# A change to a kernel

A Trainium2 kernel in raw Bass. Each change is traced through the code before it is run; then its result is given, and at the end why.

## The inputs

From the reference program:

~~~python
kernel_name = 'mk_early_fusion_d2_tok_img512_r4_581f2e'
~~~

The reference program's inputs, by name, type and shape:

~~~text
x: float32 [32, 3, 112, 112]
txt: float32 [32, 77, 128]
L0_tok_W_patch: float32 [768, 128]
L0_tok_b_patch: float32 [128]
L0_tok_pos_embed: float32 [1, 49, 128]
L0_tok_W_coord: float32 [128, 8]
L0_tok_b_coord: float32 [8]
L0_tok_W_spinor: float32 [128, 4]
L0_tok_b_spinor: float32 [4]
L0_tok_W_embed: float32 [8, 128]
L0_tok_b_embed: float32 [128]
L0_tok_ln_gamma: float32 [128]
L0_tok_ln_beta: float32 [128]
L0_tok_W_out: float32 [128, 128]
L0_tok_b_out: float32 [128]
L0_attn_W_dq: float32 [128, 64]
L0_attn_W_uq: float32 [64, 128]
L0_attn_W_qr: float32 [64, 16]
L0_attn_W_dkv: float32 [128, 85]
L0_attn_W_ukv: float32 [85, 256]
L0_attn_W_kr: float32 [128, 16]
L0_attn_W_o: float32 [128, 128]
L0_attn_q_ln_g: float32 [64]
L0_attn_q_ln_b: float32 [64]
L0_attn_kv_ln_g: float32 [85]
L0_attn_kv_ln_b: float32 [85]
L0_ffn_expert_sel: float32 [32, 128]
L0_ffn_keys: float32 [32, 128, 128]
L0_ffn_values: float32 [32, 128, 128]
L1_attn_w_qkv: float32 [384, 128]
L1_attn_w_agg: float32 [128, 128]
L1_attn_b_agg: float32 [128]
L1_ffn_Wq: float32 [1024, 128]
L1_ffn_bq: float32 [1024]
L1_ffn_keys: float32 [8, 2, 128, 64]
L1_ffn_w_down_embed: float32 [16384, 128]
L1_ffn_w_up_embed: float32 [16384, 128]
~~~

## The kernel

This version passes the check below. Parts that the changes do not touch are left out, as marked.

~~~python
import math
from contextlib import ExitStack
import concourse.bass as bass
import numpy as np
from concourse import mybir
F32 = mybir.dt.float32
BF16 = mybir.dt.bfloat16
U32 = mybir.dt.uint32
I32 = mybir.dt.int32
ALU = mybir.AluOpType
ACT = mybir.ActivationFunctionType
AXX = mybir.AxisListType.X
B, D = 32, 128
PAIRS = B // 2
IMG, PATCH, CH = 112, 16, 3
SIDE = IMG // PATCH
NTOK = SIDE * SIDE
NTXT = 77
S = NTOK + NTXT
KCH = CH * PATCH * PATCH // 128
DC, DS = 8, 4
# ... lines 22 to 32 left out
QUARTERS = 2 * KPT // QK
HK = QK // 2
LANES, HALFTOK = 128, S // 2
# ... lines 36 to 44 stand in the diff
RSQRT_MAGIC = float(0x5F1FFFF9)
RSQRT_STEPS = [(0.703952253, 0.703952253 * 2.38924456), (0.5 * (1 + 3.2e-7), 1.5 * (1 + 3.2e-7))]
# ... lines 47 to 81 stand in the diff
        a_v b_hnT2 b_q a_expsa b_k a_expsb a_pTa a_pTb b_v b_expsa b_expsb b_pTa b_pTb b_oT a_oT
        b_hnT3 b_qha b_qhb b_softmax
# ... lines 84 to 95 stand in the diff
            "w_q": (RQ, 256), "w_k": (RKV, 256), "w_kr": (128, 256), "w_v": (RKV, D), "w_o": (128, D),
            "rope_q": (128, S), "rope_k": (128, S), "mask": (S, S)},
    "moe": {"sel": (128, E0), "iota": (S, E0), "keys": (128, E0 * H0), "values": (128, E0 * D)},
    "at1": {"w_q": (128, 256), "w_k": (128, 256), "w_v": (128, D), "w_o": (128, D), "b_o": (1, D)},
    "pk": {"w_q": (128, PH * 128), "b_q": (128, PH), "keys": (128, PH * NE), "iota": (S, TOPK),
           "lane": (S, LANES), "nth": (S, GCOLS)},
}
def columns(pack):
    at, out = 0, {}
# ... lines 105 to 109 left out
    def __init__(self, sem, per, credit=0):
        self.sem, self.per, self.credit = sem, per, credit
    def at(self, pair, n):
        return pair * self.per + (n + self.credit)
class Chain:
    def __init__(self, steps, pair, start=0, end=None):
        self.steps, self.pair, self.n, self.sem = steps, pair, start, steps.sem
        self.last = steps.per if end is None else end
    def after(self, n):
        self.n += n
        assert self.n <= self.steps.per
        return self.steps.at(self.pair, self.n)
# ... lines 122 to 125 left out
def fusion_program(nc, patches, txt, packs, rows, out):
    ctx = ExitStack()
    with ctx:
        def sb(name, shape, dt=F32):
            return ctx.enter_context(nc.sbuf_tensor("s_" + name, shape, dt))
        def signal(name, per, credit=0):
            return Signal(ctx.enter_context(nc.semaphore(name)), per, credit)
        where, packed = {}, {}
# ... lines 134 to 138 left out
        def W(pack, name):
            return where[pack, name]
        ident = W("tok", "ident")
        posb = sb("posb", [128, NTOK])
        ident16 = sb("ident16", [S, S], BF16)
        mask16 = sb("mask16", [S, S], BF16)
# ... lines 145 to 177 left out
        selidx = sb("selidx", [S, 2, 8], U32)
# ... lines 179 to 184 left out
        i8 = sb("i8", [S, 2, PH, 2, TOPK], U32)
        sums = sb("sums", [S, PH, TOPK, TOPK])
        best = sb("best", [S, 2 * PH, TOPK])
        bpos = sb("bpos", [S, 2 * PH, TOPK], U32)
        place = [sb(f"place{n}", [S, 2 * PH, TOPK], U32) for n in range(2)]
# ... lines 190 to 193 left out
        tail = sb("tail", [S, 2, GCOLS])
        ez = sb("ez", [S, 2 * PH, TOPK])
        esum = sb("esum", [S, 2 * PH, 1])
        wnext = sb("wnext", [S, KPT])
        qnext = sb("qnext", [S, 2, D])
        idx = sb("idx", [LANES, 2, GCOLS], U32)
        ring = sb("ring", [LANES, SLOTS, QK, 2 * D])
        moved_rows = sb("moved_rows", [S, 2, 2 * D])
        wcur = sb("wcur", [S, 2, KPT])
        hcur = sb("hcur", [S, 2, D])
        xd, ga, gb, gu, gt, gv, val = (sb(n, [S, 2, QK]) for n in ("xd", "ga", "gb", "gu", "gt", "gv", "val"))
        yT = sb("yT", [128, 2, S])
        y = sb("y", [S, 2, D])
        ps = ctx.enter_context(nc.psum_tensor("ps", [128, 8, 512], F32))
        qcur = ps[0:S, 6, 0:2 * D].rearrange("p (j d) -> p j d", j=2)
        idx_ps = ps[0:LANES, 6, 3 * D:3 * D + 2 * GCOLS].rearrange("p (j c) -> p j c", j=2)
        def row_of(k, r):
            if r < gathers_of(k):
                return ring[0:S, k % SLOTS, r, :]
            return moved_rows[:, k // (QUARTERS // 2), :]
        HID_BANKS, QH_BANKS = (2, 5), (5, 2, 3, 5)
        def bank(n, rows_, width):
# ... lines 216 to 221 stand in the diff
        txt_in = signal("txt_in", 16)
        xT_mm = signal("xT_mm", 1)
        xT_sb = signal("xT_sb", 1)
# ... lines 225 to 265 left out
        idx_ready = [signal(f"idx_ready{n}", 1) for n in range(2)]
        idxf_sb = signal("idxf_sb", 2)
        idx_mm = signal("idx_mm", 2)
# ... lines 269 to 275 left out
        yT_sb = signal("yT_sb", 2, credit=2)
# ... lines 277 to 294 left out
        def _(pool):
            with pool.Fori(0, PAIRS) as pair:
                for k in range(NQ):
                    if k % HQ == 0:
                        pool.wait_ge(idx_ready[k // HQ].sem, idx_ready[k // HQ].at(pair, 1))
                        pool.sem_inc(passed_pool, 1)
                    pool.wait_ge(up_mm.sem, up_mm.at(pair, k - SLOTS + 1))
                    pool.sem_inc(passed_pool, 1)
                    pool.wait_ge(moved[k % SLOTS].sem, moved[k % SLOTS].at(pair, 2 * 16 * (k // SLOTS)))
                    pool.sem_inc(passed_pool, 1)
# ... lines 305 to 311 left out
        def _(sp):
            def load_patches(pair):
                sp.wait_ge(xT_mm.sem, xT_mm.at(pair, 0))
# ... lines 315 to 317 left out
            def load_txt(pair):
                sp.wait_ge(h1_sb.sem, h1_sb.at(pair, 0))
# ... lines 320 to 322 left out
            def move(pair, k):
                j, n, at = k // HQ, gathers_of(k), (k % HQ) * QK
                if k % HQ == 0:
                    sp.wait_ge(up_mm.sem, up_mm.at(pair - 1, (j + 1) * HQ))
                    sp.sem_inc(passed_sp, 1)
                sp.wait_ge(gathered[k % SLOTS].sem, gathered[k % SLOTS].at(pair, 16 * n * (k // SLOTS + 1)))
                for half in range(2):
                    sp.dma_start(moved_rows[half * HALFTOK + at:half * HALFTOK + at + n, j, :],
                                 ring[S + half:S + half + 1, k % SLOTS, 0:n, :]
                                 ).then_inc(moved[k % SLOTS].sem, 16)
            def store(pair, j):
                sp.wait_ge(y_sb.sem, y_sb.at(pair, j + 1))
                sp.dma_start(out[bass.ds(pair * 2 + j, 1), :, :].rearrange("a s d -> s (a d)"),
# ... lines 336 to 349 left out
                move(pair, HQ + 3)
            sp.sem_inc(stored[0].sem, 16)
# ... lines 352 to 360 stand in the diff
            sp.dma_start(packed["pk"][:, :], packs["pk"]).then_inc(loaded["pk"].sem, 16)
            for pair in (1, 2):
# ... lines 363 to 365 left out
            with sp.Fori(4, PAIRS) as ahead:
# ... lines 367 to 370 left out
            for j in range(2):
                sp.wait_ge(stored[j].sem, stored[j].at(PAIRS - 1, 16))
        @block.tensor
        def _(pe):
            def mm(out_, lhsT, rhs, start=True, stop=True):
                return pe.matmul(out_, lhsT, rhs, start=start, stop=stop)
            def transposes(src, b, rows_=S):
                for j in range(2):
                    last = pe.transpose(ps[0:src.shape[2], b, j * rows_:(j + 1) * rows_], src[:, j, :],
                                        ident[0:rows_, 0:rows_])
# ... lines 381 to 394 stand in the diff
                last.then_inc(cs_mm.sem, 1)
            def a_ck(pair):
                pe.wait_ge(ck_sb.sem, ck_sb.at(pair, 1))
                pe.sem_inc(passed_pe, 1)
                transposes(ck, 4, NTOK).then_inc(ckT_mm.sem, 1)
            def a_enh(pair):
                pe.wait_ge(ckT_sb.sem, ckT_sb.at(pair, 1))
                for j in range(2):
                    o_ = ps[0:NTOK, 4, j * D:(j + 1) * D]
                    mm(o_, xT[:, j, :], ident, True, False)
                    last = mm(o_, ckT[:, j, :], W("tok", "w_emb"), False, True)
                last.then_inc(xenh_mm.sem, 1)
            def a_xnT(pair):
                pe.wait_ge(xn_sb.sem, xn_sb.at(pair, 1))
                pe.sem_inc(passed_pe, 1)
                transposes(xn, 4, NTOK).then_inc(xnT_mm.sem, 1)
            def a_h0(pair):
                pe.wait_ge(xnT_sb.sem, xnT_sb.at(pair, 1))
                for j in range(2):
                    o_ = ps[0:NTOK, 4, j * D:(j + 1) * D]
                    mm(o_, xnT[:, j, :], W("tok", "w_out"), True, False)
                    last = mm(o_, W("tok", "ones")[:, 0:NTOK], W("tok", "b_out"), False, True)
                last.then_inc(h0_mm.sem, 1)
            def a_hnT(pair):
                pe.wait_ge(hnA_sb.sem, hnA_sb.at(pair, 1))
                transposes(hnA, 4).then_inc(hnTA_mm.sem, 1)
            def a_down(pair):
                if isinstance(pair, int):
                    pe.wait_ge(loaded["at0"].sem, 16)
# ... lines 424 to 427 left out
            def a_cT(pair):
                pe.wait_ge(cn_sb.sem, cn_sb.at(pair, 1))
                pe.sem_inc(passed_pe, 1)
                for j in range(2):
                    pe.transpose(ps[0:RQ, 4, j * S:(j + 1) * S], cn[:, j, 0:RQ], ident[0:S, 0:S])
                    last = pe.transpose(ps[0:RKV, 4, (2 + j) * S:(3 + j) * S], cn[:, j, RQ:RQ + RKV],
                                        ident[0:S, 0:S])
                last.then_inc(cT_mm.sem, 1)
            def a_q(pair):
                pe.wait_ge(cT_sb.sem, cT_sb.at(pair, 1))
                for g in range(2):
                    last = mm(ps[:, 4, g * 2 * S:(g + 1) * 2 * S], W("at0", "w_q")[:, g * 128:(g + 1) * 128],
                              cqT[:, :, :])
                last.then_inc(qkv_mm[0].sem, 1)
            def a_k(pair):
                pe.wait_ge(qk_sb[0].sem, qk_sb[0].at(pair, 1))
                for g in range(2):
                    o_ = ps[:, 4, g * 2 * S:(g + 1) * 2 * S]
                    mm(o_, W("at0", "w_k")[:, g * 128:(g + 1) * 128], ckvT[:, :, :], True, False)
                    last = mm(o_, W("at0", "w_kr")[:, g * 128:(g + 1) * 128], hnTA[:, :, :], False, True)
                last.then_inc(qkv_mm[0].sem, 1)
            def a_v(pair):
                pe.wait_ge(qk_sb[0].sem, qk_sb[0].at(pair, 2))
                for j in range(2):
                    last = mm(ps[0:S, 4, j * D:(j + 1) * D], ckvT[:, j, :], W("at0", "w_v"))
                last.then_inc(qkv_mm[0].sem, 1)
            def head_scores(n, part):
                for c in (2 * part, 2 * part + 1):
                    j, g = SLOT_OF[c]
                    for b in range(4):
                        r = HROWS * b
                        last = mm(ps[0:S, b, c * S:(c + 1) * S], qT[r:r + HROWS, g, j, :],
# ... lines 460 to 465 stand in the diff
                for b in range(4):
                    mm(ps[0:S, b, 0:HB * S].rearrange("p (h s) -> p h s", h=HB), ident16[:, :],
                       mask16[:, :].unsqueeze(1).broadcast_to([S, HB, S]), True, False)
# ... lines 469 to 476 left out
            def prob_transposes(pair, n, part):
                for b in (2 * part, 2 * part + 1):
                    pe.wait_ge(exp_sb[n].sem, exp_sb[n].at(pair, b + 1))
                    for h in range(HB):
                        last = pe.transpose(ps[0:S, b, h * S:(h + 1) * S], prob[:, b * HB + h, :],
# ... lines 482 to 487 stand in the diff
                    for c, (j, g) in enumerate(SLOT_OF):
                        h = j * HEADS + g * HB + b
                        last = mm(ps[0:S, to, h * (DH + 1):(h + 1) * (DH + 1)], probT[:, b * HB + c, :],
# ... lines 491 to 496 left out
            def output_projection(pair, n, to):
                pe.wait_ge(oT_sb[n].sem, oT_sb[n].at(pair, 1))
                for j in range(2):
                    o_ = ps[0:S, to, j * D:(j + 1) * D]
                    last = mm(o_, oT[n][:, j, :], W(f"at{n}", "w_o"), True, n == 0)
                    if n == 1:
                        last = mm(o_, W("tok", "ones")[:, 0:S], W("at1", "b_o"), False, True)
# ... lines 504 to 507 left out
            def b_logits(pair):
                if isinstance(pair, int):
                    pe.wait_ge(loaded["moe"].sem, 16)
                pe.wait_ge(hnTB_sb.sem, hnTB_sb.at(pair, 1))
                for j in range(2):
                    last = mm(ps[0:S, 5, j * E0:(j + 1) * E0], hnTB[:, j, :], W("moe", "sel"))
# ... lines 514 to 539 left out
            def b_q(pair):
                if isinstance(pair, int):
                    pe.wait_ge(loaded["at1"].sem, 16)
# ... lines 543 to 547 left out
            def b_k(pair):
# ... lines 549 to 553 left out
            def b_v(pair):
# ... lines 555 to 558 left out
            def b_qh(pair, part):
                if isinstance(pair, int):
                    pe.wait_ge(loaded["pk"].sem, 16)
# ... lines 562 to 584 left out
            def spread(j):
                def lanes(pair):
                    pe.wait_ge(idxf_sb.sem, idxf_sb.at(pair, j + 1))
                    mm(idx_ps[:, j, :], ident[0:S, :], idxf[:, j, 0:GCOLS], True, False)
                    mm(idx_ps[:, j, :], W("pk", "lane"), tail[:, j, :], False, True).then_inc(idx_mm.sem, 1)
                return lanes
            def e_up(k, part):
                def up(pair):
                    j = k // HQ
                    pe.wait_ge(scaled_sb.sem, scaled_sb.at(pair, 2 * k + part + 1))
                    if k % HQ == 0 and part == 0:
                        pe.wait_ge(yT_sb.sem, yT_sb.at(pair, j - 1))
                    for r in range(part * HK, (part + 1) * HK):
                        last = pe.matmul(ps[0:D, 7, j * S:(j + 1) * S], row_of(k, r)[:, D:2 * D],
                                         ident[0:S, 0:S], start=k % HQ == 0 and r == 0,
# ... lines 600 to 603 left out
            def e_back(j):
                def back(pair):
                    pe.wait_ge(yT_sb.sem, yT_sb.at(pair, j + 1))
                    pe.wait_ge(y_sb.sem, y_sb.at(pair, j))
                    pe.transpose(ps[0:S, 6, 2 * D:3 * D], yT[:, j, :], ident).then_inc(y_mm.sem, 1)
                return back
            def pieces(with_a):
                return {
                    "a_x": a_x, "a_cs": a_cs, "a_ck": a_ck, "a_enh": a_enh, "a_xnT": a_xnT, "a_h0": a_h0,
                    "a_hnT": a_hnT, "a_down": a_down, "a_cT": a_cT, "a_q": a_q, "a_k": a_k, "a_v": a_v,
                    "a_scoresa": a_scores_a, "a_scoresb": lambda p: scores_b(p, 0),
                    "a_pTa": lambda p: prob_transposes(p, 0, 0), "a_pTb": lambda p: prob_transposes(p, 0, 1),
                    "a_pva": lambda p: weighted_values(p, 0, 4, 0), "a_pvb": lambda p: weighted_values(p, 0, 4, 1),
                    "a_oT": lambda p: output_transposes(p, 0, 4), "a_out": lambda p: output_projection(p, 0, 4),
                    "b_hnT1": lambda p: b_hnT(p, 1, 5), "b_hnT2": lambda p: b_hnT(p, 2, 5),
                    "b_hnT3": lambda p: b_hnT(p, 3, 5), "b_logits": b_logits,
                    "b_q": b_q, "b_k": b_k, "b_v": b_v,
                    "b_scoresa": lambda p: b_scores_a(p, with_a), "b_scoresb": lambda p: scores_b(p, 1),
                    "b_pTa": lambda p: prob_transposes(p, 1, 0), "b_pTb": lambda p: prob_transposes(p, 1, 1),
                    "b_pva": lambda p: weighted_values(p, 1, 5, 0), "b_pvb": lambda p: weighted_values(p, 1, 5, 1),
                    "b_oT": lambda p: output_transposes(p, 1, 5), "b_out": lambda p: output_projection(p, 1, 5),
                    "b_qha": lambda p: b_qh(p, 0), "b_qhb": lambda p: b_qh(p, 1),
                    "b_keys0a": b_keys(0), "b_keys1a": b_keys(1),
# ... lines 627 to 637 stand in the diff
            with pe.Fori(1, PAIRS - 2) as pair:
                run(SCHEDULE["pe"], pieces(True), z=pair - 1, e=pair, b=pair + 1, a=pair + 2)
            run(SCHEDULE["pe"], pieces(False), z=PAIRS - 3, e=PAIRS - 2, b=PAIRS - 1)
# ... lines 641 to 643 left out
        def _(act):
            def copy(out_, in_, scale=1.0):
                return act.activation(out_, in_, ACT.Copy, scale=scale)
            def flat(t):
                return t.rearrange("p j s -> p (j s)")
            def a_ck(pair):
                act.wait_ge(ckT_mm.sem, ckT_mm.at(pair, 1))
                copy(flat(ckT[:, :, :]), bank(4, DC + 1, 2 * NTOK)).then_inc(ckT_sb.sem, 1)
            def a_xnT(pair):
                act.wait_ge(xnT_mm.sem, xnT_mm.at(pair, 1))
                act.activation(flat(xnT[:, :, :]), bank(4, 128, 2 * NTOK), ACT.Identity,
                               scale=W("tok", "ln_g"), bias=W("tok", "ln_b")).then_inc(xnT_sb.sem, 1)
            def a_hnT(pair):
# ... lines 657 to 662 stand in the diff
                act.activation(flat(ckvT[:, :, :]), ps[0:RKV, 4, 2 * S:4 * S], ACT.Identity,
                               scale=W("at0", "kv_g"), bias=W("at0", "kv_b")).then_inc(cT_sb.sem, 1)
            def values(pair, n, from_):
                act.wait_ge(qkv_mm[n].sem, qkv_mm[n].at(pair, 3))
                copy(vA[n][:, :, 0:DH], bank(from_, S, 2 * D).rearrange("p (h d) -> p h d", d=DH)
                     ).then_inc(v_sb[n].sem, 1)
            def exps(pair, n, part):
                act.wait_ge(nmx_sb[n].sem, nmx_sb[n].at(pair, part + 1))
                for g in range(part * HEADS, (part + 1) * HEADS):
                    last = act.activation(prob[:, g, :], ps[0:S, g // HB, (g % HB) * S:(g % HB + 1) * S],
# ... lines 673 to 675 left out
            def prob_transposes(pair, n, part, with_a=False):
                if with_a:
                    act.wait_ge(pv_mm[0].sem, pv_mm[0].at(pair + 1, 1))
                if n == 0 and (not isinstance(pair, int) or pair >= 2):
                    act.wait_ge(rows_sb.sem, rows_sb.at(pair - 2, 1))
                for b in (2 * part, 2 * part + 1):
                    act.wait_ge(probT_mm[n].sem, probT_mm[n].at(pair, b + 1))
                    copy(flat(probT[:, b * HB:(b + 1) * HB, :]), bank(b, S, HB * S)).then_inc(probT_sb[n].sem, 1)
            def output_transposes(pair, n, from_):
                act.wait_ge(oT_mm[n].sem, oT_mm[n].at(pair, 1))
                copy(flat(oT[n][:, :, :]), bank(from_, 128, 2 * S)).then_inc(oT_sb[n].sem, 1)
            def b_hnT(pair, n, from_):
                act.wait_ge(hnTB_mm.sem, hnTB_mm.at(pair, n))
                copy(flat(hnTB[:, :, :]), bank(from_, 128, 2 * S)).then_inc(hnTB_sb.sem, 1)
            def b_logits(pair):
                act.wait_ge(logit_mm.sem, logit_mm.at(pair, 1))
                act.activation(flat(el[:, :, :]), bank(5, S, 2 * E0), ACT.Exp, scale=-1.0).then_inc(el_sb.sem, 1)
            def moe(n):
                def step(pair):
# ... lines 695 to 697 left out
                    act.activation(hidT[:, n % 2, :, :, :].rearrange("p e j s -> p (e j s)"),
                                   bank(HID_BANKS[n % 2], 128, EG * 2 * S), ACT.Relu).then_inc(hid_sb.sem, 1)
                return step
            def b_q(pair, with_a):
# ... lines 702 to 706 left out
            def b_k(pair):
# ... lines 708 to 710 left out
            def b_qh(pair, part):
                if isinstance(pair, int):
                    act.wait_ge(loaded["pk"].sem, 16)
# ... lines 714 to 737 left out
            def e_back(j):
                def back(pair):
                    act.wait_ge(up_mm.sem, up_mm.at(pair, (j + 1) * HQ))
                    act.wait_ge(y_mm.sem, y_mm.at(pair - 1, j + 1))
                    copy(yT[:, j, :], ps[0:D, 7, j * S:(j + 1) * S]).then_inc(yT_sb.sem, 1)
                return back
            def pieces(with_a):
                return {
                    "a_ck": a_ck, "a_xnT": a_xnT, "a_hnT": a_hnT, "a_cT": a_cT, "a_v": lambda p: values(p, 0, 4),
                    "a_expsa": lambda p: exps(p, 0, 0), "a_expsb": lambda p: exps(p, 0, 1),
                    "a_pTa": lambda p: prob_transposes(p, 0, 0), "a_pTb": lambda p: prob_transposes(p, 0, 1),
                    "a_oT": lambda p: output_transposes(p, 0, 4),
                    "b_hnT1": lambda p: b_hnT(p, 1, 5), "b_hnT2": lambda p: b_hnT(p, 2, 5),
                    "b_hnT3": lambda p: b_hnT(p, 3, 5), "b_logits": b_logits,
                    "b_q": lambda p: b_q(p, with_a), "b_k": b_k, "b_v": lambda p: values(p, 1, 5),
                    "b_expsa": lambda p: exps(p, 1, 0), "b_expsb": lambda p: exps(p, 1, 1),
                    "b_pTa": lambda p: prob_transposes(p, 1, 0, with_a),
                    "b_pTb": lambda p: prob_transposes(p, 1, 1, with_a),
                    "b_oT": lambda p: output_transposes(p, 1, 5),
                    "b_qha": lambda p: b_qh(p, 0), "b_qhb": lambda p: b_qh(p, 1), "b_softmax": lambda p: key_exps(p, 0),
                    "x_softmax": lambda p: key_exps(p, 1),
                    **{f"m{n}": moe(n) for n in range(STEPS)},
                    **{f"{ez_of(k)}_dots{k}b": e_dots(k) for k in range(NQ)},
                    **{f"{ez_of(k)}_values{k}{x}": e_values(k, part)
# ... lines 762 to 772 stand in the diff
            with act.Fori(1, PAIRS - 2) as pair:
                run(SCHEDULE["act"], pieces(True), z=pair - 1, e=pair, b=pair + 1, a=pair + 2)
# ... lines 775 to 778 left out
        def _(dve):
            def norm(c, t, srcs, dsts, done):
# ... lines 781 to 784 left out
                dve.sem_inc(passed_dve, 1)
# ... lines 786 to 807 left out
            def a_x(c, pair):
# ... lines 809 to 812 left out
            def a_cs(c, pair):
# ... lines 814 to 818 left out
                dve.tensor_tensor(sq[:, :, :], cs[:, :, DC:], cs[:, :, DC:], ALU.mult).then_inc(c.sem, 1)
                dve.wait_ge(c.sem, c.after(1))
                dve.tensor_reduce(ck[:, :, DC:DC + 1], sq[:, :, :], AXX, ALU.add).then_inc(c.sem, 1)
# ... lines 822 to 824 left out
            def a_enh(c, pair):
# ... lines 826 to 828 left out
            def a_h0(c, pair):
# ... lines 830 to 835 left out
            def a_down(c, pair):
# ... lines 837 to 863 left out
            def a_out(c, pair):
# ... lines 865 to 867 left out
            def b_norm1(c, pair):
                dve.wait_ge(h1_sb.sem, h1_sb.at(pair, 1))
                norm_pair(c, 1, h1, hnB, hnB_sb)
            def b_router(c, pair):
# ... lines 872 to 876 left out
                dve.sem_inc(passed_dve, 1)
# ... lines 878 to 880 left out
                dve.sem_inc(passed_dve, 1)
# ... lines 882 to 893 left out
            def moe(n):
                def step(c, pair):
# ... lines 896 to 908 left out
                    dve.sem_inc(moe_sb.sem, 1)
                return step
            def b_norm2(c, pair):
                norm_pair(c, 1, h1, hnB, hnB_sb)
            def b_out(c, pair):
# ... lines 914 to 921 left out
            def b_keys(j):
                def top(c, pair):
                    for m in range(2):
                        dve.wait_ge(sub_mm.sem, sub_mm.at(pair, j * 2 + m + 1))
                        dve.sem_inc(passed_dve, 1)
# ... lines 927 to 930 left out
            def b_places(j):
                def places(c, pair):
                    dve.wait_ge(c.sem, c.after(0))
                    dve.sem_inc(passed_dve, 1)
# ... lines 935 to 939 left out
            def b_best(j):
                def best_sums(c, pair):
                    grid = [S, PH, TOPK, TOPK]
                    dve.tensor_tensor(sums[:, :, :, :], s8[:, j, :, 0, :].unsqueeze(3).broadcast_to(grid),
                                      s8[:, j, :, 1, :].unsqueeze(2).broadcast_to(grid), ALU.add
                                      ).then_inc(c.sem, 1)
                    dve.wait_ge(c.sem, c.after(1))
                    dve.sem_inc(passed_dve, 1)
                    for h in range(PH):
                        dve.max(best[:, j * PH + h, :], sums[:, h, :, :].rearrange("p a b -> p (a b)")
                                ).then_inc(c.sem, 1)
                    dve.wait_ge(c.sem, c.after(PH))
                    dve.sem_inc(passed_dve, 1)
                    for h in range(PH):
                        dve.max_index(bpos[:, j * PH + h, :], best[:, j * PH + h, :],
                                      sums[:, h, :, :].rearrange("p a b -> p (a b)")).then_inc(c.sem, 1)
                    dve.wait_ge(c.sem, c.after(PH))
                return best_sums
            def b_rows(j):
                def best_rows(c, pair):
                    hs = slice(j * PH, (j + 1) * PH)
                    grid = [S, PH, TOPK, TOPK]
                    dve.tensor_scalar(place[0][:, hs, :], bpos[:, hs, :], 3, None, ALU.logical_shift_right
                                      ).then_inc(c.sem, 1)
                    dve.tensor_scalar(place[1][:, hs, :], bpos[:, hs, :], 7, None, ALU.bitwise_and
                                      ).then_inc(c.sem, 1)
                    dve.wait_ge(sub_read.sem, sub_read.at(pair, 2 * j + 2))
                    for t in range(2):
                        dve.wait_ge(c.sem, c.after(1))
                        dve.tensor_tensor(onehot[t], place[t][:, hs, :].unsqueeze(3).broadcast_to(grid),
                                          W("pk", "iota").unsqueeze(1).unsqueeze(1).broadcast_to(grid),
                                          ALU.is_equal).then_inc(c.sem, 1)
                    for t in range(2):
                        dve.wait_ge(c.sem, c.after(1))
                        dve.tensor_tensor(onehot[t], onehot[t], i8[:, j, :, t, :].unsqueeze(2).broadcast_to(grid),
                                          ALU.mult).then_inc(c.sem, 1)
                    for t in range(2):
                        dve.wait_ge(c.sem, c.after(1))
                        dve.tensor_reduce(picked[t][:, :, :], onehot[t], AXX, ALU.add).then_inc(c.sem, 1)
                    dve.wait_ge(c.sem, c.after(2))
                    dve.scalar_tensor_tensor(idxf[:, j, :], picked[0][:, :, :].rearrange("p h k -> p (h k)"),
                                             float(NE), picked[1][:, :, :].rearrange("p h k -> p (h k)"),
                                             ALU.mult, ALU.add).then_inc(c.sem, 1)
                    dve.wait_ge(c.sem, c.after(1))
                    if j == 1:
                        dve.sem_inc(rows_sb.sem, 1)
                    dve.tensor_scalar(tail[:, j, :], W("pk", "nth"), idxf[:, j, GCOLS:KPT], None, ALU.mult
                                      ).then_inc(idxf_sb.sem, 1)
                return best_rows
            def softmax(c, pair, j, weights):
# ... lines 990 to 993 left out
                if j == 1 and (not isinstance(pair, int) or pair > 0):
# ... lines 995 to 1000 left out
                                  esum[:, hs, :].broadcast_to([S, PH, TOPK]), ALU.mult).then_inc(c.sem, 1)
                dve.wait_ge(c.sem, c.after(1))
            def indices(c, pair, j):
                if not isinstance(pair, int) or pair > 0:
                    dve.wait_ge(gathered[SLOTS - 1].sem, gathered[SLOTS - 1].at(pair - 1, (j + 1) * 16 * (QK - 1)))
                dve.wait_ge(idx_mm.sem, idx_mm.at(pair, j + 1))
                dve.tensor_copy(idx[:, j, :], idx_ps[:, j, :]).then_inc(idx_ready[j].sem, 1)
            def e_take(c, pair):
                dve.wait_ge(y_sb.sem, y_sb.at(pair, 0))
                dve.tensor_copy(wcur[:, 0, :], wnext[:, :]).then_inc(c.sem, 1)
                dve.tensor_copy(qcur, qnext[:, :, :]).then_inc(c.sem, 1)
                dve.tensor_copy(hcur[:, :, :], h2[:, :, :]).then_inc(c.sem, 1)
                dve.wait_ge(c.sem, c.after(3))
            def e_dots(k, part):
                def dots(c, pair):
# ... lines 1016 to 1018 left out
                    if part == 1 and gathers_of(k) < QK:
                        for n in range(SLOTS):
                            dve.sem_inc(passed_dve, 1)
# ... lines 1022 to 1048 left out
            def e_sum(j):
                def total(c, pair):
                    dve.wait_ge(y_mm.sem, y_mm.at(pair, j + 1))
                    dve.wait_ge(stored[j].sem, stored[j].at(pair, 0))
                    dve.tensor_tensor(y[:, j, :], hcur[:, j, :], ps[0:S, 6, 2 * D:3 * D], ALU.add
                                      ).then_inc(y_sb.sem, 1)
                return total
            def chains(order, z=None, e=None, b=None, a=None):
# ... lines 1057 to 1063 left out
                table = {
                    "a_x": a_x, "a_cs": a_cs, "a_enh": a_enh, "a_h0": a_h0, "a_down": a_down,
                    "a_q": lambda c, p: rope(p, 1, qT, "rope_q", with_b),
                    "a_k": lambda c, p: rope(p, 2, kT, "rope_k", with_b),
                    "a_scoresb": lambda c, p: maxima(p, 0),
                    "a_pvb": lambda c, p: normalized(c, p, 0, 4), "a_out": a_out,
                    "b_norm1": b_norm1, "b_router": b_router, "b_norm2": b_norm2,
                    "b_scoresb": lambda c, p: maxima(p, 1), "b_pvb": lambda c, p: normalized(c, p, 1, 5),
# ... lines 1072 to 1078 stand in the diff
                    **{f"m{n}": moe(n) for n in range(1, STEPS + 1)},
                    **{f"{ez_of(k)}_dots{k}{x}": e_dots(k, part)
                       for k in range(NQ) for part, x in enumerate("ab")},
# ... lines 1082 to 1089 left out
            for n in range(2):
                dve.memset(vA[n][:, :, DH:DH + 1], 1.0).then_inc(consts.sem, 1)
            dve.sem_inc(y_sb.sem, 2)
            dve.wait_ge(loaded["tok"].sem, 16)
            dve.tensor_scalar(posb[:, :], W("tok", "pos"), W("tok", "b_patch"), None, ALU.add
                              ).then_inc(consts.sem, 1)
            dve.wait_ge(consts.sem, N_CONSTS)
# ... lines 1097 to 1104 left out
def _pack(pack, parts):
    cols, width = columns(pack)
    out = np.zeros((128, width), np.float32)
    for name, (r, n) in PACKS[pack].items():
        out[0:r, cols[name]:cols[name] + n] = parts[name].reshape(r, n)
    return out
def _rope_tables():
# ... lines 1112 to 1116 left out
    for rows_ in (tq, tk):
# ... lines 1118 to 1120 left out
        out.append(a.reshape(128, S))
# ... lines 1122 to 1124 left out
def _head_rows(w, rope=None, order=None):
    n = (w if w is not None else rope).shape[0]
    out = np.zeros((n, HEADS, HROWS), np.float32)
    if w is not None:
        out[:, :, 0:DH] = w.reshape(n, HEADS, DH)
    if rope is not None:
        out[:, :, DH:DH + 8] = rope.reshape(n, HEADS, 2)[:, :, order]
    return out.reshape(n, HEADS * HROWS)
def _layouts(i):
    i = {k: np.asarray(v) for k, v in i.items()}
    tq, tk = _rope_tables()
    tq = tq * np.float32(1 / math.sqrt(DH + 2))
    s, t = np.arange(S)[None, :], np.arange(S)[:, None]
# ... lines 1138 to 1145 stand in the diff
            "w_emb": np.concatenate([i["L0_tok_W_embed"], i["L0_tok_b_embed"][None]], 0),
            "ident": np.eye(128, dtype=np.float32), "ln_g": i["L0_tok_ln_gamma"], "ln_b": i["L0_tok_ln_beta"],
            "w_out": i["L0_tok_W_out"], "b_out": i["L0_tok_b_out"], "ones": np.ones(128, np.float32)},
        "at0": {
# ... lines 1150 to 1155 left out
            "rope_q": tq, "rope_k": tk, "mask": np.where(s > t, np.float32(MASKED), np.float32(0.0))},
# ... lines 1157 to 1163 left out
        "pk": {
            "w_q": i["L1_ffn_Wq"].T, "b_q": i["L1_ffn_bq"].reshape(PH, 128).T,
            "keys": i["L1_ffn_keys"].transpose(1, 3, 0, 2),
            "iota": np.tile(np.arange(TOPK, dtype=np.float32)[None], (S, 1)),
            "lane": (np.arange(LANES)[None] == S + np.arange(S)[:, None] // HALFTOK).astype(np.float32),
            "nth": (np.arange(GCOLS)[None] == np.arange(S)[:, None] % HALFTOK).astype(np.float32)},
    }
    x = i["x"].reshape(PAIRS, 2, CH, SIDE, PATCH, SIDE, PATCH).transpose(0, 2, 4, 6, 1, 3, 5)
    x = x.reshape(PAIRS, KCH, 128, 2 * NTOK).transpose(0, 2, 1, 3).reshape(PAIRS, 128, KCH * 2 * NTOK)
# ... lines 1173 to 1189 left out
~~~

## The check

Each version is built for the chip and then run in the instruction-level simulator with its race detector on. The run must end, and the outputs must be finite and agree with the reference within bounds. A version can fail by a data race, a semaphore race, a deadlock, NaN or inf, wrong values, a read of memory that it has not written, or a refusal by the build. The simulator fills memory that was never written with NaN and refuses most reads of bytes that still belong to an earlier tile.

## Change 1, to the kernel above

~~~diff
--- before.py
+++ after.py
@@ -36,9 +36,9 @@
 GCOLS = KPT - 1
 def gathers_of(k):
     return QK - 1 if k % (QUARTERS // 2) == QUARTERS // 2 - 1 else QK
-A_STEPS, B_STEPS, E_STEPS, X_STEPS = 45, 175, 155, 29
+A_STEPS, B_STEPS, E_STEPS, X_STEPS = 45, 201, 155, 3
 E_MAIN = E_STEPS - (QK + 3)
-N_CONSTS = 5
+N_CONSTS = 3
 SLOTS = 4
 EPS = 1e-5
 MASKED = -1e30
@@ -47,35 +47,34 @@
 GELU_A, GELU_B = math.sqrt(2 / math.pi), 0.044715 * math.sqrt(2 / math.pi)
 SCHEDULE = {
     "pe": """
-        a_x b_hnT1 a_cs z_up7a b_logits a_ck m0 a_enh z_up7b m1 m2 z_back1 a_xnT m3 a_h0 m4 m5 a_hnT m6 a_down
+        a_x b_hnT1 a_cs b_logits a_ck m0 a_enh m1 m2 z_up7a a_xnT m3 a_h0 z_up7b m4 m5 z_back1 a_hnT m6 a_down
         m7 m8 a_cT m9 m10 m11 a_q m12 m13 m14 m15 m16 a_k e_up0a a_v a_scoresa a_scoresb b_hnT2 e_up0b
-        b_q a_pTa x_spread1 b_k a_pTb a_pva a_pvb b_v b_scoresa b_scoresb e_up1a e_up1b e_up2a b_pTa b_pTb b_pva
-        b_pvb b_oT b_out a_oT e_up2b e_up3a b_hnT3 e_up3b b_qha b_qhb e_back0 b_keys0a b_keys1a a_out b_spread0 e_up4a
-        e_up4b e_up5a e_up5b e_up6a e_up6b
+        b_q a_pTa b_k a_pTb a_pva a_pvb b_v b_scoresa b_scoresb e_up1a e_up1b b_pTa b_pTb b_pva b_pvb
+        b_oT e_up2a b_out a_oT e_up2b b_hnT3 b_qha b_qhb b_keys0a e_up3a e_up3b b_keys1a e_back0 b_spread0
+        a_out e_up4a e_up4b b_spread1 e_up5a e_up5b e_up6a e_up6b
     """.split(),
     "act": """
-        z_dots7b z_values7a z_values7b b_hnT1 b_logits a_ck m0 m1 m2 z_back1 a_xnT m3 m4 m5 a_hnT m6 m7 m8 m9
+        b_hnT1 b_logits a_ck m0 z_dots7b m1 z_values7a m2 z_values7b a_xnT m3 m4 m5 z_back1 a_hnT m6 m7 m8 m9
         a_cT m10 m11 e_dots0b m12 m13 m14 m15 e_values0a e_values0b a_v b_hnT2 a_expsa a_expsb b_q
-        x_softmax a_pTa a_pTb b_k e_dots1b e_values1a e_values1b b_v e_dots2b e_values2a b_expsa
-        b_expsb b_pTa b_pTb e_values2b e_dots3b e_values3a b_oT e_values3b e_dots4b b_hnT3 b_qha b_qhb e_back0
-        a_oT e_values4a e_values4b e_dots5b b_softmax e_values5a e_values5b e_dots6b e_values6a
-        e_values6b
+        x_softmax a_pTa a_pTb b_k e_dots1b b_v e_values1a e_values1b b_expsa b_expsb e_dots2b b_pTa b_pTb
+        e_values2a e_values2b b_oT a_oT b_hnT3 b_qha b_qhb e_dots3b e_values3a e_values3b e_back0 e_dots4b
+        e_values4a e_values4b b_softmax e_dots5b e_values5a e_values5b e_dots6b e_values6a e_values6b
     """.split(),
     "dve": """
-        z_dots7a z_dots7b z_values7a b_norm1 a_x a_cs b_router a_enh m1 m2 m3 z_sum1 e_take a_h0 m4
-        e_dots0a m5 m6 a_down m7 m8 m9 e_dots0b m10 m11 a_q e_values0a m12 m13 m14 m15 m16 a_k b_norm2
-        x_best1a a_scoresb x_best1b x_softmax x_idx1 e_dots1a e_dots1b e_values1a e_dots2a a_pvb
-        e_dots2b e_values2a e_dots3a b_scoresb e_dots3b e_values3a b_pvb e_dots4a b_out e_dots4b
-        e_sum0 e_values4a e_dots5a e_dots5b b_keys0a b_keys0b b_best0a b_best0b b_keys1a b_keys1b
-        a_out e_values5a b_idx0 b_softmax e_dots6a e_dots6b e_values6a
+        b_norm1 a_x a_cs b_router z_dots7a z_dots7b x_idx1 a_enh z_values7a m1 m2 m3 a_h0 m4 m5 z_sum1 e_take
+        m6 a_down m7 e_dots0a m8 m9 m10 e_dots0b m11 a_q e_values0a m12 m13 m14 m15 m16 a_k b_norm2
+        a_scoresb x_softmax e_dots1a e_dots1b e_values1a a_pvb e_dots2a b_scoresb e_dots2b e_values2a b_pvb
+        e_dots3a b_out e_dots3b b_keys0a e_values3a b_keys0b b_best0a b_best0b b_keys1a b_idx0 b_keys1b
+        e_dots4a e_dots4b e_sum0 b_best1a e_values4a b_best1b a_out e_dots5a e_dots5b b_softmax e_values5a
+        e_dots6a e_dots6b e_values6a
     """.split(),
 }
 START = {
     "pe": """
         a_x b_hnT1 a_cs b_logits a_ck m0 a_enh m1 m2 a_xnT m3 a_h0 m4 m5 a_hnT m6 a_down m7 m8 a_cT m9
         m10 a_q m11 m12 m13 m14 m15 m16 a_k a_v a_scoresa b_hnT2 a_scoresb b_q b_k a_pTa a_pTb b_v
-        b_scoresa b_scoresb a_pva a_pvb b_pTa b_pTb b_pva b_pvb b_oT a_oT b_out b_hnT3 a_out b_qha
-        b_qhb b_keys0a b_keys1a b_spread0
+        b_scoresa b_scoresb a_pva a_pvb b_pTa b_pTb b_pva b_pvb b_oT b_out a_oT b_hnT3 b_qha
+        b_qhb b_keys0a a_out b_keys1a b_spread0 b_spread1
     """.split(),
     "act": """
         b_hnT1 b_logits a_ck m0 m1 m2 a_xnT m3 m4 m5 m6 a_hnT m7 m8 a_cT m9 m10 m11 m12 m13 m14 m15
@@ -84,12 +83,13 @@
     """.split(),
     "dve": """
         b_norm1 a_x a_cs b_router a_enh m1 m2 m3 a_h0 m4 m5 m6 a_down m7 m8 m9 m10 m11 m12 m13 m14 a_q
-        m15 m16 a_k b_norm2 a_scoresb b_scoresb a_pvb b_pvb b_out a_out b_keys0a b_keys0b b_best0a
-        b_best0b b_idx0 b_keys1a b_keys1b b_softmax
+        m15 m16 a_k b_norm2 a_scoresb b_scoresb a_pvb b_pvb b_out b_keys0a b_keys0b b_best0a
+        b_best0b b_idx0 b_keys1a b_keys1b a_out b_best1a b_best1b b_softmax
     """.split(),
 }
 PACKS = {
-    "tok": {"w_patch": (128, KCH * D), "pos": (128, NTOK), "b_patch": (128, 1), "w_cs": (128, DC + DS),
+    "patch": {"w_patch": (128, KCH * D)},
+    "tok": {"pos": (128, NTOK), "b_patch": (128, 1), "w_cs": (128, DC + DS),
             "b_cs": (NTOK, DC + DS), "w_emb": (DC + 1, D), "ident": (128, 128), "ln_g": (128, 1),
             "ln_b": (128, 1), "w_out": (128, D), "b_out": (1, D), "ones": (1, 128)},
     "at0": {"w_down": (128, RQ + RKV), "q_g": (RQ, 1), "q_b": (RQ, 1), "kv_g": (RKV, 1), "kv_b": (RKV, 1),
@@ -216,6 +216,7 @@
             return ps[0:rows_, n, 0:width]
         loaded = {pack: signal("loaded_" + pack, 0) for pack in PACKS}
         consts = signal("consts", 0)
+        mask_sb = signal("mask_sb", 0)
         passed_pool, passed_pe, passed_dve, passed_sp = (
             ctx.enter_context(nc.semaphore("passed_" + e)) for e in ("pool", "pe", "dve", "sp"))
         patches_in = signal("patches_in", 16)
@@ -352,9 +353,9 @@
             sp.sem_inc(stored[1].sem, 16)
             for n in range(SLOTS):
                 sp.sem_inc(moved[n].sem, 2 * 2 * 16)
-            sp.dma_start(packed["tok"][:, :], packs["tok"]).then_inc(loaded["tok"].sem, 16)
             load_patches(0)
             load_txt(0)
+            sp.dma_start(packed["tok"][:, :], packs["tok"]).then_inc(loaded["tok"].sem, 16)
             sp.dma_start(packed["at0"][:, :], packs["at0"]).then_inc(loaded["at0"].sem, 16)
             sp.dma_start(packed["moe"][:, :], packs["moe"]).then_inc(loaded["moe"].sem, 16)
             sp.dma_start(packed["at1"][:, :], packs["at1"]).then_inc(loaded["at1"].sem, 16)
@@ -381,14 +382,16 @@
                 return last
             def a_x(pair):
                 if isinstance(pair, int):
-                    pe.wait_ge(loaded["tok"].sem, 16)
+                    pe.wait_ge(loaded["patch"].sem, 16)
                 pe.wait_ge(patches_in.sem, patches_in.at(pair, 16))
                 pe.wait_ge(h1_sb.sem, h1_sb.at(pair, 0))
                 for c in range(KCH):
-                    last = mm(bank(4, 128, 2 * NTOK), W("tok", "w_patch")[:, c * D:(c + 1) * D],
+                    last = mm(bank(4, 128, 2 * NTOK), W("patch", "w_patch")[:, c * D:(c + 1) * D],
                               pT[:, c, :], c == 0, c == KCH - 1)
                 last.then_inc(xT_mm.sem, 1)
             def a_cs(pair):
+                if isinstance(pair, int):
+                    pe.wait_ge(loaded["tok"].sem, 16)
                 pe.wait_ge(xT_sb.sem, xT_sb.at(pair, 1))
                 for j in range(2):
                     last = mm(ps[0:NTOK, 4, j * 12:(j + 1) * 12], xT[:, j, :], W("tok", "w_cs"))
@@ -460,6 +463,8 @@
                                   kT[r:r + HROWS, g, j, :], n == 1, n == 1 or c == 3)
                 return last
             def a_scores_a(pair):
+                if isinstance(pair, int):
+                    pe.wait_ge(mask_sb.sem, 2)
                 pe.wait_ge(qk_sb[0].sem, qk_sb[0].at(pair, 2))
                 if not isinstance(pair, int) or pair > 0:
                     pe.wait_ge(moe_sb.sem, moe_sb.at(pair - 1, STEPS))
@@ -482,6 +487,8 @@
                                             ident[0:S, 0:S])
                     last.then_inc(probT_mm[n].sem, 1)
             def weighted_values(pair, n, to, part):
+                if isinstance(pair, int):
+                    pe.wait_ge(consts.sem, N_CONSTS)
                 pe.wait_ge(v_sb[n].sem, v_sb[n].at(pair, 1))
                 for b in (2 * part, 2 * part + 1):
                     pe.wait_ge(probT_sb[n].sem, probT_sb[n].at(pair, b + 1))
@@ -627,11 +634,10 @@
                     **{f"m{n}": moe(n) for n in range(STEPS + 1)},
                     **{f"{ez_of(k)}_up{k}{x}": e_up(k, part) for k in range(NQ) for part, x in enumerate("ab")},
                     "e_back0": e_back(0), "z_back1": e_back(1),
-                    "b_spread0": spread(0), "x_spread1": spread(1),
+                    "b_spread0": spread(0), "b_spread1": spread(1),
                 }
             pe.sem_inc(up_mm.sem, NQ)
             pe.sem_inc(y_mm.sem, 2)
-            pe.wait_ge(consts.sem, N_CONSTS)
             run(SCHEDULE["pe"], pieces(True), a=0)
             run(START["pe"], pieces(True), b=0, a=1)
             run(SCHEDULE["pe"], pieces(True), e=0, b=1, a=2)
@@ -657,6 +663,9 @@
                 act.wait_ge(hnTA_mm.sem, hnTA_mm.at(pair, 1))
                 copy(flat(hnTA[:, :, :]), bank(4, 128, 2 * S)).then_inc(hnTA_sb.sem, 1)
             def a_cT(pair):
+                if isinstance(pair, int) and pair == 0:
+                    act.wait_ge(loaded["at0"].sem, 16)
+                    copy(mask16[:, :], W("at0", "mask")).then_inc(mask_sb.sem, 1)
                 act.wait_ge(cT_mm.sem, cT_mm.at(pair, 1))
                 act.activation(flat(cqT[:, :, :]), ps[0:RQ, 4, 0:2 * S], ACT.Identity,
                                scale=W("at0", "q_g"), bias=W("at0", "q_b"))
@@ -762,11 +771,10 @@
                        for k in range(NQ) for part, x in enumerate("ab")},
                     "e_back0": e_back(0), "z_back1": e_back(1),
                 }
+            act.dma_start(packed["patch"][:, :], packs["patch"]).then_inc(loaded["patch"].sem, 16)
+            act.sem_inc(yT_sb.sem, 2)
             act.wait_ge(loaded["tok"].sem, 16)
-            act.wait_ge(loaded["at0"].sem, 16)
-            act.sem_inc(yT_sb.sem, 2)
-            copy(ident16[:, :], ident[0:S, 0:S]).then_inc(consts.sem, 1)
-            copy(mask16[:, :], W("at0", "mask")).then_inc(consts.sem, 1)
+            copy(ident16[:, :], ident[0:S, 0:S]).then_inc(mask_sb.sem, 1)
             run(SCHEDULE["act"], pieces(True), a=0)
             run(START["act"], pieces(True), b=0, a=1)
             run(SCHEDULE["act"], pieces(True), e=0, b=1, a=2)
@@ -1072,7 +1080,7 @@
                     "b_out": b_out,
                     "b_best0a": b_best(0), "b_best0b": b_rows(0), "b_idx0": lambda c, p: indices(c, p, 0),
                     "b_softmax": lambda c, p: softmax(c, p, 0, wnext[:, :]),
-                    "x_best1a": b_best(1), "x_best1b": b_rows(1), "x_idx1": lambda c, p: indices(c, p, 1),
+                    "b_best1a": b_best(1), "b_best1b": b_rows(1), "x_idx1": lambda c, p: indices(c, p, 1),
                     "x_softmax": lambda c, p: softmax(c, p, 1, wcur[:, 1, :]),
                     **{f"b_keys{j}a": b_keys(j) for j in range(2)}, **{f"b_keys{j}b": b_places(j) for j in range(2)},
                     "e_take": e_take, "e_sum0": e_sum(0), "z_sum1": e_sum(1),
@@ -1138,8 +1146,8 @@
     kv = i["L0_attn_W_ukv"]
     w1 = i["L1_attn_w_qkv"].reshape(3, D, D).transpose(0, 2, 1)
     packs = {
+        "patch": {"w_patch": i["L0_tok_W_patch"].reshape(KCH, 128, D).transpose(1, 0, 2)},
         "tok": {
-            "w_patch": i["L0_tok_W_patch"].reshape(KCH, 128, D).transpose(1, 0, 2),
             "pos": i["L0_tok_pos_embed"][0].T, "b_patch": i["L0_tok_b_patch"],
             "w_cs": np.concatenate([i["L0_tok_W_coord"], i["L0_tok_W_spinor"]], 1),
             "b_cs": np.tile(np.concatenate([i["L0_tok_b_coord"], i["L0_tok_b_spinor"]])[None], (NTOK, 1)),
~~~

### Trace

1. Hunks in order.
 - Constants: B_STEPS 175→201, X_STEPS 29→3, N_CONSTS 5→3.
 - SCHEDULE: PE, ACT and DVE orders change; START: PE and DVE orders change. `x_spread1`, `x_best1a`, `x_best1b` become `b_` pieces. `x_idx1` and `x_softmax` stay with the e pair. `z_` and `e_` pieces move.
 - PACKS: `w_patch` leaves "tok" for a new pack "patch".
 - New semaphore `mask_sb`.
 - SP: the tok load is issued after patches and txt.
 - PE `a_x` waits for patch; `a_cs` waits for tok.
 - PE `a_scores_a` waits `mask_sb` ≥ 2; `weighted_values` waits consts ≥ 3.
 - PE table renames spread(1) (bank 6) and drops the start-up consts wait.
 - ACT: mask16 is copied in `a_cT` of pair 0; the patch DMA moves to the ACT queue; ident16 increments `mask_sb`.
 - DVE table renames; `_layouts` gains "patch".

2. Step counts. `b_best` increments the chain 1 + 2·PH times. `b_rows` does so 2+2+2+2+1 = 9 times; its last instruction increments `idxf_sb` instead. The moved total is 10 + 2·PH, and 201−175 = 29−3 = 26, so PH = 8 on both sides. That agrees with TOPK = 8, KPT = 64, QK = 16, GCOLS = 63. Each pair now runs one `b_best1a`/`b_best1b` in its b pass, START included for pair 0. The counts close.

3. Constants and loads. consts now gets two memsets and posb, 3 in all, from DVE only. `mask_sb` gets ident16 and mask16, 2 in all, from ACT only, so ≥ 2 has one meaning. ident16 and mask16 are first read in the PE scores, behind `pe.wait_ge(mask_sb.sem, 2)`. The ones column of vA is read in `weighted_values`, behind consts 3. `ident` is not used by PE before `a_cs`, which waits for tok. ACT waits for tok before ident16 and for at0 before mask16 and q_g.

4. Did the old consts wait also cover at0 for DVE? It did, since mask16 needed at0. DVE's rope uses `rope_q`. Its lines are left out, but it works on the q product, which PE issues after `a_down`'s `pe.wait_ge(loaded["at0"].sem, 16)`. The order is carried through PE as long as rope waits for that product. For the start-up cycle question, `load_patches(0)` waits `xT_mm.at(0, 0)` and `load_txt(0)` waits `h1_sb.at(0, 0)`. With the default credit both are 0, so tok is reached. No fault is shown.

5. Buffers of the moved half. `idxf[:, 1]` and `tail[:, 1]` are rewritten by the next pair's `b_best1b`. Before it DVE runs `x_idx1`, with `dve.wait_ge(idx_mm.sem, idx_mm.at(pair, j + 1))`, so PE has read them. `best[:, 8:16]` is rewritten after `x_softmax`, whose closing `dve.wait_ge(c.sem, c.after(1))` covers its read. For probT, ACT waits `rows_sb.at(pair - 2, 1)` before a_pT. In the iteration with a = p, pair p−2 was b one iteration earlier, so its rows finish first. `idx[:, 1]` is guarded by `gathered[SLOTS - 1].at(pair - 1, 2 * 16 * 15)`. These close.

6. Deadlock. PE's `b_spread0` needs DVE `b_best0b`; DVE's `b_idx0` needs `b_spread0`. Between PE's `b_keys0a` and `b_spread0` stand `e_up3a` and `e_up3b`; `b_keys1a`, already fed; and `e_back0`, fed by ACT after `e_values3b`; the e pieces need DVE `e_values3a`, earlier than `b_best0b`. `e_sum0` needs `e_back0`, already issued. PE `b_spread1` stands after `e_up4b`, which needs DVE `e_values4a`, and then needs `b_best1b`, the next DVE piece. DVE `a_out` needs PE `a_out`, issued before `e_up4a`. `z_up7a` needs `z_values7a`, behind DVE `a_enh`, whose PE part is earlier. START has the same direction. No cycle appears in the printed order.

7. Bank 6. It holds `qcur = ps[0:S, 6, 0:2 * D]`, columns 256 to 383 for y, and `idx_ps` at 384 to 509. PE writes y and idx there; DVE writes qcur in `e_take`. The left-out dots lines are the natural readers of qcur, as the query against the gathered rows. The Trainium skill's PSUM page states that a TensorE write and a VectorE read in one bank and quadrant at the same time collide even at disjoint columns, with wrong data. Is each PE write kept apart from the dots?

8. Before the change, the order was arranged so.
 - `x_spread1` was released by `x_best1b`; DVE then ran `x_softmax` and `x_idx1`, which waits idx_mm, before `e_dots1a`.
 - `b_spread0` was released by `b_best0b`; DVE had no dots piece before `b_idx0`.
 - `e_back0` on ACT stood after ACT `e_dots4b`, and DVE went from `e_dots4b` to `e_sum0`, which waits y_mm.

9. After the change, `e_back0` and `b_spread0` both precede the completion for which `b_idx0` waits. DVE reaches `e_dots4a` only after `b_idx0`, and `e_dots3b` precedes `e_values3a`, which `e_back0` needs. These two stay apart. `z_back1` falls before `z_sum1`, with the dots of 7 earlier and `e_dots0a` later. It too stays apart.

10. `b_spread1` is different. It is released by `b_best1b`'s last instruction, `).then_inc(idxf_sb.sem, 1)`. DVE goes on with `a_out e_dots5a e_dots5b b_softmax e_values5a e_dots6a e_dots6b`, and in the next iteration `z_dots7a z_dots7b` before `x_idx1`. The wait on `idx_mm.at(pair, 2)` comes only in `x_idx1`. PE meanwhile runs `e_up4a e_up4b b_spread1`, two matmuls into `idx_ps[:, 1, :]`, with only the idxf wait. Does DVE `a_out` order it? Its PE piece is issued before `b_spread1`, so it says nothing about it. `e_up5a` comes after `b_spread1`, but dots 5 need no up 5.

11. First meeting: START has no e pieces, so pair 0's `b_spread1` meets no dots, and `x_idx1` then waits for it. In the run with e=0, b=1, a=2, `b_spread1` of pair 1 has nothing ordering it against `e_dots5a` of pair 0 on rows 0 to 125 of bank 6. The same holds in every Fori trip. The columns differ (0–255 against 447–509), but the collision rule goes by bank and quadrant.

12. Remaining places: the patch pack is filled from `_layouts` under the same name, and `a_x` reads it after its 16. Bank 7 reuse is held by PE's wait in `e_back` before the later ups. Nothing more appears.

13. Ranking: the one fault found is the unordered PE write of `b_spread1` beside DVE's reads of qcur in bank 6, a PSUM bank conflict first possible in the e=0 run. What could spare it is an unprinted dots line. The forecast is a data race.

Verdict before the run: it fails with a data race (chance of passing: 20 in 100).

### Result

The version failed with a data race.

~~~text
PsumBankConflict: PSUM bank conflict (core 0): PE WRITE(ps) and the earlier DVE READ(ps) both use PSUM bank 6, partitions 0-31, and nothing orders them: the earlier instruction is DVE instruction #877 and engine PE is only synchronized with DVE instructions through #867.
Prior Instruction I-5960 : DVE TENSOR_TENSOR_REDUCE out=[dt.float32@s_ring_set+5120:[[16384, 126], [1, 128]], dt.float32@s_xd_set+20:[[32, 126], [1, 1]]] in=[dt.float32@s_ring_set+5120:[[16384, 126], [1, 128]], dt.float32@ps_set+3200:[[4096, 126], [1, 128]], 0, 1] isa_opcode=174 verify=True op_name=TENSOR_TENSOR_REDUCE rd1_en=True subdim=0 shape=CustomDveShape.TTSS imm2=0.0 row=1 perf_max=0 stateful=False 
Current Instruction I-1809 :  PE Matmult wait:S[idxf_sb]>=4 out=[dt.float32@ps_set+3519:[[4096, 128], [1, 63]]] in=[dt.float32@s_idxf_set+64:[[128, 126], [1, 63]], dt.float32@s_w_tok_set+202:[[716, 126], [1, 128]]] start_tensor_calc=True stop_tensor_calc=False tile_size=(128, 128) tile_position=(0, 0) 
  Fil
~~~

## Trying a fix

Steps 10 and 11: PE I-1809 (`idxf_sb` ≥ 4) is pair 1's `b_spread1`; DVE #877 is pair 0's `e_dots5a`, past #867. DVE must await `idx_mm` before more dots. Step 9's `b_idx0` guard likely vanishes without b, so `e_sum0` must precede `e_dots4a`.

~~~diff
--- before.py
+++ after.py
@@ -66,5 +66,5 @@
         a_scoresb x_softmax e_dots1a e_dots1b e_values1a a_pvb e_dots2a b_scoresb e_dots2b e_values2a b_pvb
         e_dots3a b_out e_dots3b b_keys0a e_values3a b_keys0b b_best0a b_best0b b_keys1a b_idx0 b_keys1b
-        e_dots4a e_dots4b e_sum0 b_best1a e_values4a b_best1b a_out e_dots5a e_dots5b b_softmax e_values5a
+        e_sum0 e_dots4a e_dots4b b_best1a e_values4a b_best1b a_out e_dots5a e_dots5b b_softmax e_values5a
         e_dots6a e_dots6b e_values6a
     """.split(),
@@ -994,4 +994,6 @@
                     dve.tensor_scalar(tail[:, j, :], W("pk", "nth"), idxf[:, j, GCOLS:KPT], None, ALU.mult
                                       ).then_inc(idxf_sb.sem, 1)
+                    if j == 1:
+                        dve.wait_ge(idx_mm.sem, idx_mm.at(pair, 2))
                 return best_rows
             def softmax(c, pair, j, weights):
~~~

The `idx_mm` wait holds DVE until both `b_spread1` matmuls finish, and the earlier `e_sum0` does the same for `e_back0`, with or without a b pair. PE needs only `e_values4a` and `e_values3a`, both earlier on DVE, so neither wait closes a cycle. No step count changes. Left-out pieces or another hidden hazard of the reordered schedules remain the risk; the printed order favours a pass. Chance of passing: 77 in 100.

The patched version passed the check.

The pass confirms the missing wait, though not on a chip. The `idx_mm` wait cures the fault and gives up the overlap of `b_spread1` with DVE `a_out`, which a wait just before `e_dots5a` would keep. The `e_sum0` move is not proven: it guesses at left-out runs without b. "PE needs only `e_values4a` and `e_values3a`" is false: `b_spread1` also waits for `idxf_sb`, from DVE's `b_best1b`. That increment stands before the new wait on DVE, so it closes no cycle.

## Why change 1 failed

The rule that decides is the message's own: two engines in one PSUM bank and the same partitions need an order between them, disjoint columns included. Before the change, `x_idx1` held DVE until `x_spread1` was done, ahead of `e_dots1a`. A chip would be harmed when the two overlap: the Trainium skill's PSUM page says such accesses raise `PSUM_COLLISION`, and a colliding read mostly returns wrong data (not run).

The trace in hindsight. The forecast was right. Steps 10 and 11 decided it, and hold: they found `b_spread1` of pair 1 unordered against `e_dots5a` of pair 0. Step 7 took the dots as readers of `qcur` from left-out lines, and the message's DVE operand confirms it. Step 11's collision rule is borne out, and the message leaves no unprinted wait to order that pair. Step 9 keeps `e_back0` apart from `e_dots4a` through `b_idx0`, which speaks only for runs with a b pair; the patched version moves `e_sum0` for the others, and no run tested that alone. Step 4's rope order rests on left-out lines, and "The same holds in every Fori trip" was not run.

To carry over. When a piece that touches PSUM moves to another point in a pipelined schedule, find the wait that kept it apart from the other engine's accesses to its bank and partitions, disjoint columns included, and check that this wait or another order still does so.
